# A change to a kernel

A Trainium2 kernel in raw Bass. Each change is traced through the code before it is run; then its result is given, and at the end why.

## The inputs

From the reference program:

~~~python
kernel_name = 'mk_recurrent_d4_jaxref_r8_f5cb34'
~~~

The reference program's inputs, by name, type and shape:

~~~text
L0_attn_X: float32 [2, 1024, 128]
L0_attn_Wq: float32 [2048, 128]
L0_attn_Wk: float32 [2048, 128]
L0_attn_Wv: float32 [2048, 128]
L0_attn_Wo: float32 [128, 2048]
L0_attn_lambda_q1: float32 [8, 128]
L0_attn_lambda_k1: float32 [8, 128]
L0_attn_lambda_q2: float32 [8, 128]
L0_attn_lambda_k2: float32 [8, 128]
L0_attn_rms_scale: float32 [256]
L0_ffn_w1_w: float32 [512, 128]
L0_ffn_w1_s: float32 [512]
L0_ffn_w2_w: float32 [512, 128]
L0_ffn_w2_s: float32 [512]
L0_ffn_h1_w: float32 [512, 512]
L0_ffn_h1_s: float32 [512]
L0_ffn_h2_w: float32 [512, 512]
L0_ffn_h2_s: float32 [512]
L0_ffn_w3_w: float32 [128, 512]
L0_ffn_w3_s: float32 [128]
L1_attn_W_qkv: float32 [384, 128]
L1_attn_W_o: float32 [128, 128]
L1_ffn_gate_w: float32 [8, 128]
L1_ffn_expert_w1: float32 [8, 128, 256]
L1_ffn_expert_w2: float32 [8, 256, 128]
L1_ffn_ln_gamma: float32 [128]
L1_ffn_ln_beta: float32 [128]
L2_attn_attn_circuit_params: float32 [16, 8]
L2_attn_ffn_circuit_params: float32 [16]
L2_attn_w1: float32 [512, 16]
L2_attn_b1: float32 [512]
L2_attn_w2: float32 [128, 512]
L2_attn_b2: float32 [128]
L2_attn_gamma1: float32 [128]
L2_attn_beta1: float32 [128]
L2_attn_gamma2: float32 [128]
L2_attn_beta2: float32 [128]
L2_ffn_gate_w: float32 [16, 128]
L2_ffn_Wg: float32 [16, 512, 128]
L2_ffn_Wu: float32 [16, 512, 128]
L2_ffn_Wd: float32 [16, 128, 512]
L2_ffn_Sg: float32 [256, 128]
L2_ffn_Su: float32 [256, 128]
L2_ffn_Sd: float32 [128, 256]
L3_attn_W1: float32 [128, 384]
L3_attn_b1: float32 [384]
L3_attn_W2: float32 [128, 128]
L3_attn_b2: float32 [128]
L3_ffn_kernel: float32 [128, 128]
L3_ffn_bias: float32 [128]
L3_ffn_a: float32 [128, 16]
L3_ffn_b: float32 [16, 128]
~~~

## The kernel

This version passes the check below. Parts that the changes do not touch are left out, as marked.

~~~python
import math
from contextlib import ExitStack
import numpy as np
import concourse.bass as bass
from concourse import mybir
F32 = mybir.dt.float32
F32R = mybir.dt.float32r
BF16 = mybir.dt.bfloat16
U32 = mybir.dt.uint32
I32 = mybir.dt.int32
ALU = mybir.AluOpType
ACT = mybir.ActivationFunctionType
AX = mybir.AxisListType
ADD, SUB, MUL, MAX, MIN = ALU.add, ALU.subtract, ALU.mult, ALU.max, ALU.min
T = 2048
NT = 16
# ... lines 17 to 23 left out
class Prog:
# ... lines 25 to 31 left out
    def op(self, e, fn, *after):
        t = Tok(e)
        self.q[e].append((fn, self._flat(after) + self.floor[e], t, False))
# ... lines 35 to 39 left out
    def dma(self, e, fn, *after):
# ... lines 41 to 43 left out
        mine.append(t)
        self.q[e].append((fn, self._flat(after) + self.floor[e] + prev, t, True))
# ... lines 46 to 50 left out
    def _flat(cls, xs):
        out = []
        for x in xs:
            if isinstance(x, (list, tuple)):
                out += cls._flat(x)
            elif x is not None:
                out.append(x)
        return out
    def barrier(self):
        ends = [t for t in self.last.values() if t is not None]
        for e in self.ENGINES:
            self.floor[e] = self.floor[e] + [t for t in ends]
    def emit(self, nc, ctx):
# ... lines 64 to 72 left out
        for e, d in self.dmas.items():
            for n, t in enumerate(d):
                t.sem, t.value = rings[e][n % self.NDMA], 16 * (n // self.NDMA + 1)
        block = ctx.enter_context(nc.Block())
        def run(e, eng):
            seen = {}
            for fn, after, t, is_dma in self.q[e]:
                need = {}
                for d in after:
                    k = id(d.sem)
                    if d.value > seen.get(k, 0) and d.value > need.get(k, (None, 0))[1]:
# ... lines 84 to 87 left out
                ins = fn(eng)
# ... lines 89 to 100 left out
        self.free = []
class Ring:
    def __init__(self, aps):
        self.slots = [Slot(a) for a in aps]
        self.n = 0
    def next(self):
        s = self.slots[self.n % len(self.slots)]
        self.n += 1
        return s
def f(ap):
    return ap.bitcast(F32)
LAYERS = (0, 1, 2, 3)
def make_consts():
# ... lines 114 to 133 left out
    for k, v in c.items():
        off[k] = (cols, cols + v.shape[1])
        cols += v.shape[1]
        parts.append(v)
    return off, np.ascontiguousarray(np.concatenate(parts, axis=1))
def build(nc, A, out, dbg=None):
    P = Prog()
    ctx = ExitStack()
    with ctx:
        uses = {}
        def sb(name, shape, dt=F32, where=None):
            uses[name] = uses.get(name, 0) + 1
            if uses[name] > 1:
                name = f"{name}_{uses[name]}"
            return (where or ctx).enter_context(nc.sbuf_tensor(name, shape, dt))
        PS = ctx.enter_context(nc.psum_tensor("PS", [128, 8, 512], F32))
        def bank(b, n=1):
            return PS[:, b:b + n, :].rearrange("p b c -> p (b c)")
        off, _ = make_consts()
        ncol = max(v[1] for v in off.values())
        C = sb("C", [128, ncol])
        t_c = P.dma("sp", lambda e: e.dma_start(C[:, :], A["consts"]))
        X = sb("X", [128, NT, 128])
        t_x = P.dma("sp", lambda e: e.dma_start(X[:, :, :], A["L0_attn_X"].rearrange("b (n p) d -> p (b n) d", p=128)))
        def cst(k, rows=slice(0, 128)):
# ... lines 159 to 161 left out
        P.floor["pe"].append(t_c)
        P.floor["dve"].append(t_c)
        P.floor["act"].append(t_c)
        P.floor["pool"].append(t_c)
# ... lines 166 to 170 left out
        def dve(fn, *after):
            return P.op("dve", fn, *after)
        def act(fn, *after):
            return P.op("act", fn, *after)
        def pool(fn, *after):
            return P.op("pool", fn, *after)
        def pe(fn, *after):
            return P.op("pe", fn, *after)
        def copy(e, o, i, *after):
            if e == "act":
                return P.op("act", lambda g: g.activation(o, i, ACT.Copy), *after)
            return P.op(e, lambda g: g.tensor_copy(o, i), *after)
        def tt(e, o, a, b, op, *after):
            return P.op(e, lambda g: g.tensor_tensor(o, a, b, op), *after)
        def ts(e, o, a, s1, s2, op0, op1, *after):
            if s2 is None:
                return P.op(e, lambda g: g.tensor_scalar(o, a, s1, None, op0), *after)
            return P.op(e, lambda g: g.tensor_scalar(o, a, s1, s2, op0, op1), *after)
        def stt(o, a, s, b, op0, op1, *after):
            return P.op("dve", lambda g: g.scalar_tensor_tensor(out=o, in0=a, scalar=s, in1=b, op0=op0, op1=op1),
                        *after)
        def fn(o, i, func, scale, bias, *after):
            return P.op("act", lambda g: g.activation(o, i, func, scale=scale, bias=bias), *after)
        def mm(o, l, r, start, stop, *after, skip=False):
            return P.op("pe", lambda g: g.matmul(o, l, r, start=start, stop=stop, skip_group_check=skip), *after)
        def tr(o, i, *after):
            n = i.shape[0]
            return P.op("pe", lambda g: g.transpose(o, i, ident[0:n, 0:n]), *after)
        def split(src, hi, lo, *after, ehi="act", elo="dve"):
            a = copy(ehi, hi, src, *after)
            b = tt(elo, lo, src, f(hi), SUB, a)
            return [a, b]
        def mm3(o, l, r, start, stop, *after):
            mm(o, l[0], r[0], start, False, *after)
            mm(o, l[0], r[1], False, False)
            return mm(o, l[1], r[0], False, stop)
        def rstd_of(v, r, tmp, n, eps_ap, *after):
            a = fn(tmp, v, ACT.Sqrt, 1.0, eps_ap, *after)
            return dve(lambda g: g.reciprocal(r, tmp), a)
        def stats(src, mean, var, *after):
# ... lines 211 to 213 left out
            a = tt("dve", mean, me, mo, ADD, ts_[-1])
            b = tt("dve", d, me, mo, SUB, ts_[-1])
            c = tt("dve", var, ve, vo, ADD, ts_[-1])
            a2 = ts("dve", mean, mean, 0.5, None, MUL, None, a)
            b2 = tt("dve", d, d, d, MUL, b)
            b3 = ts("dve", d, d, 0.25, None, MUL, None, b2)
            return stt(var, var, 1.0 / 128, d, MUL, ADD, c, b3, a2)
        def norm(src, dst, *after):
# ... lines 222 to 224 left out
            return [ts("dve", dst[:, i, :], src[:, i, :], mean[:, i:i + 1], r[:, i:i + 1], SUB, MUL, b)
                    for i in range(NT)]
        def to_T(src, toks, banks, sink):
            ring = Ring([bank(b) for b in banks])
            for c in range(4):
                s = ring.next()
                for j in range(4):
                    t = tr(s.ap[:, j * 128:(j + 1) * 128], src[:, 4 * c + j, :], toks[4 * c + j], s.free if j == 0 else None)
                s.free = sink(c, s.ap, t)
        def layer0():
            with ExitStack() as L:
                H, S2 = 8, 1.0 / math.sqrt(128)
                LI = 0.8 - 0.6 * math.exp(-0.3)
                xh, xl = sb("xh", [128, T], F32R, L), sb("xl", [128, T], F32R, L)
                lam_q = XNT[:, :].rearrange("p (i n) -> p i n", i=2)
                lam_k = G[:, :, :].rearrange("p (i a) d -> p i (a d)", i=2)
                lam = [lam_q[:, 0, :], lam_k[:, 0, :], lam_q[:, 1, :], lam_k[:, 1, :]]
                lm = sb("lm", [128, 4, 8], F32, L)
                nlam = lm[:, 3, :]
                tl = [P.dma("sp", lambda e, i=i, n=n: e.dma_start(
                    lam[i], A[n].rearrange("(o h) d -> o (h d)", o=1).to_broadcast([128, 1024])))
                    for i, n in enumerate(("L0_attn_lambda_q1", "L0_attn_lambda_k1", "L0_attn_lambda_q2", "L0_attn_lambda_k2"))]
                tn = norm(X, XN, t_x)
                xt = []
                def sink(c, ps, t):
                    cs = slice(512 * c, 512 * c + 512)
                    r = split(ps, xh[:, cs], xl[:, cs], t)
                    xt.extend(r)
                    return r
                to_T(XN, tn, (0, 1, 2, 3), sink)
                for i in (0, 2):
                    a = tt("dve", lam[i], lam[i], lam[i + 1], MUL, tl)
                    b = dve(lambda g, i=i: g.tensor_reduce(lm[:, i // 2, :], lam[i].rearrange("p (h d) -> p h d", h=8), AX.X, ADD), a)
                c = fn(lm[:, 0:2, :], lm[:, 0:2, :], ACT.Exp, 1.0, 0.0, b)
                d = tt("dve", nlam, lm[:, 1, :], lm[:, 0, :], SUB, c)
                t_lam = ts("dve", nlam, nlam, -LI, None, ADD, None, d)
                ST = sb("ST", [128, T], F32, L)
                with ExitStack() as K:
                    attn0(K, H, S2, LI, xh, xl, xt, nlam, t_lam, ST)
                P.barrier()
                with ExitStack() as K:
                    ffn0(K, xh, xl, ST)
            P.barrier()
        def attn0(K, H, S2, LI, xh, xl, xt, nlam, t_lam, ST):
            wraw = sb("wraw", [128, 2, 3, 256], F32, K)
            wh, wl = sb("wh", [128, 3, 256], F32R, K), sb("wl", [128, 3, 256], F32R, K)
            woraw = sb("woraw", [128, 2, 2, 128], F32, K)
            woh, wol = sb("woh", [128, 2, 128], F32R, K), sb("wol", [128, 2, 128], F32R, K)
            rms = sb("rmsv", [128, 2], F32, K)
            qh, ql = sb("qh", [128, 2, 1024], F32R, K), sb("ql", [128, 2, 1024], F32R, K)
            kh, kl = sb("kh", [128, 2, 1024], F32R, K), sb("kl", [128, 2, 1024], F32R, K)
            vh, vl = sb("vh", [128, 8, 256], F32R, K), sb("vl", [128, 8, 256], F32R, K)
            E = sb("E", [128, 2, 2, 1024], F32, K)
            D = Ring([sb(f"D{i}", [128, 1024], F32, K)[:, :] for i in range(2)])
            dth, dtl = sb("dth", [128, 2, 1024], F32R, K), sb("dtl", [128, 2, 1024], F32R, K)
            O = sb("O", [128, 8, 256], F32, K)
# ... lines 281 to 287 stand in the diff
            PJ = Slot(bank(7))
            Es = [[Slot(E[:, i, j, :]) for j in range(2)] for i in range(2)]
            DT = [Slot(i) for i in range(2)]
            t_r = P.dma("sp", lambda e: e.dma_start(rms[:, :], A["L0_attn_rms_scale"].rearrange("(c p) -> p c", p=128),
                                                    allow_slow_non_contiguous=True))
            rms_t = ts("dve", rms[:, :], rms[:, :], 1.0 - LI, None, MUL, None, t_r)
            units = [(b, h) for b in range(2) for h in range(H)]
            loads, wsplit = {}, [None, None]
            def load(u):
                h = units[u][1]
                ts_ = [P.dma("sp", lambda e, n=n, i=i: e.dma_start(wraw[:, u % 2, i, :], A[n][:, h * 256:h * 256 + 256]), wsplit[u % 2])
                       for i, n in enumerate(("WqT", "WkT", "WvT"))]
                ts_.append(P.dma("sp", lambda e: e.dma_start(
                    woraw[:, u % 2, :, :], A["WoT"][h * 256:h * 256 + 256, :].rearrange("(c p) d -> p c d", p=128)), wsplit[u % 2]))
# ... lines 302 to 440 stand in the diff
                hi, lo = sb("h" + name, shape, F32R, K), sb("l" + name, shape, F32R, K)
                d = P.dma("sp", lambda e: e.dma_start(raw[:], src))
                a = copy("pool", hi[:], raw[:], d)
                b = tt("pool", lo[:], raw[:], f(hi[:]), SUB, a)
                return (hi, lo), [a, b]
            def col(name, n):
                v = sb("c" + name, [128, n], F32, K)
                return v, P.dma("sp", lambda e: e.dma_start(v[:, :], A[name].rearrange("(c p) -> p c", p=128),
                                                            allow_slow_non_contiguous=True))
            (w1h, w1l), t1 = wload("w1", [128, 512], A["w1T"])
            (w2h, w2l), t2 = wload("w2", [128, 512], A["w2T"])
            (g1h, g1l), t3 = wload("g1", [128, 4, 512], A["h1T"].rearrange("(c p) n -> p c n", p=128))
            (g2h, g2l), t4 = wload("g2", [128, 4, 512], A["h2T"].rearrange("(c p) n -> p c n", p=128))
            (w3h, w3l), t5 = wload("w3", [128, 4, 128], A["w3T"].rearrange("(c p) n -> p c n", p=128))
            s1, d1 = col("L0_ffn_w1_s", 4)
            s2, d2 = col("L0_ffn_w2_s", 4)
            s3, d3 = col("L0_ffn_h1_s", 4)
            s4, d4 = col("L0_ffn_h2_s", 4)
            s5, d5 = col("L0_ffn_w3_s", 1)
            hb = [[(sb(f"hh{j}", [128, 4, 512], F32R, K), sb(f"hl{j}", [128, 4, 512], F32R, K)) for j in range(3)]]
            tmp = Ring([sb(f"ft{i}", [128, 512], F32, K)[:, :] for i in range(4)])
            gt = Ring([sb(f"gt{i}", [128, 512], F32, K)[:, :] for i in range(2)])
            R = Ring([bank(i) for i in range(8)])
            pend = []
            hfree = [[None] * 3, [None] * 3]
            prodT = []
            for c in range(4):
                cs = slice(512 * c, 512 * c + 512)
                b = 0
                tk = [[], [], []]
                def put(j, m, src_t, tm):
                    h_, l_ = hb[b][j]
                    a = copy("pool", h_[:, m, :], tm.ap, src_t, hfree[b][j])
                    bb = tt("dve", l_[:, m, :], tm.ap, f(h_[:, m, :]), SUB, a)
                    tm.free = [bb]
                    tk[j].extend([a, bb])
                for m in range(4):
                    ms = slice(128 * m, 128 * m + 128)
                    pa, pb_ = R.next(), R.next()
                    a = mm3(pa.ap, (w1h[:, ms], w1l[:, ms]), (xh[:, cs], xl[:, cs]), True, True, t1, pa.free)
                    bb = mm3(pb_.ap, (w2h[:, ms], w2l[:, ms]), (xh[:, cs], xl[:, cs]), True, True, t2, pb_.free)
                    tm = tmp.next()
                    s_ = fn(tm.ap, pa.ap, ACT.Silu, s1[:, m:m + 1], 0.0, a, d1, tm.free)
                    pa.free = [s_]
                    v = stt(tm.ap, pb_.ap, s2[:, m:m + 1], tm.ap, MUL, MUL, bb, s_, d2)
                    pb_.free = [v]
                    put(0, m, v, tm)
                for j, (gh, gl), sv, dd, tw in ((0, (g1h, g1l), s3, d3, t3), (1, (g2h, g2l), s4, d4, t4)):
                    hh, hl = hb[b][j]
                    for m in range(4):
                        ms = slice(128 * m, 128 * m + 128)
                        pa = R.next()
                        for k in range(4):
                            a = mm3(pa.ap, (gh[:, k, ms], gl[:, k, ms]), (hh[:, k, :], hl[:, k, :]), k == 0, k == 3,
                                    tw, tk[j], pa.free if k == 0 else None)
                        tm = tmp.next()
                        s_ = fn(tm.ap, pa.ap, ACT.Gelu, sv[:, m:m + 1], 0.0, a, dd, tm.free)
# ... lines 498 to 502 left out
                for k in range(4):
                    a = mm3(pa.ap, (w3h[:, k, :], w3l[:, k, :]), (hh[:, k, :], hl[:, k, :]), k == 0, k == 3, t5, tk[2],
# ... lines 505 to 507 left out
                s_ = fn(g_.ap, pa.ap, ACT.Silu, s5[:, 0:1], 0.0, a, d5, g_.free)
                pa.free = [s_]
                p_ = tt("dve", ST[:, cs], ST[:, cs], g_.ap, MUL, s_)
                g_.free = [p_]
                pb_ = R.next()
                for j in range(4):
                    t = tr(pb_.ap[:, 128 * j:128 * j + 128], ST[:, 512 * c + 128 * j:512 * c + 128 * j + 128], p_, pb_.free if j == 0 else None)
                r = tt("dve", X[:, 4 * c:4 * c + 4, :], X[:, 4 * c:4 * c + 4, :], pb_.ap.rearrange("p (j d) -> p j d", j=4), ADD, t)
# ... lines 516 to 523 left out
        def prep(K):
            tn = norm(X, XN, t_x)
            xh, xl = sb("xh", [128, T], F32R, K), sb("xl", [128, T], F32R, K)
            xt, xf = [], []
            def sink(c, ps, t):
                cs = slice(512 * c, 512 * c + 512)
                w = copy("act", XNT[:, cs], ps, t)
                a = copy("act", xh[:, cs], ps, t)
                b = tt("dve", xl[:, cs], XNT[:, cs], f(xh[:, cs]), SUB, a, w)
                xt.extend([a, b])
                xf.append(w)
                return [w, a]
            to_T(XN, tn, (0, 1, 2, 3), sink)
            return xh, xl, xt, xf, tn
        def layer_norm(src, dst, gam, bet, *after):
            a = norm(src, dst, *after)
            g = bc(gam[0], [128, 128, NT]).rearrange("p d n -> p n d")
            b = bc(bet[0], [128, 128, NT]).rearrange("p d n -> p n d")
            c = tt("dve", dst, dst, g, MUL, a, gam[1])
            return tt("dve", dst, dst, b, ADD, c, bet[1])
        def wsplit2(K, name, shape, src, eng="pool"):
            raw = sb("r_" + name, shape, F32, K)
            hi, lo = sb("h_" + name, shape, F32R, K), sb("l_" + name, shape, F32R, K)
            d = load(raw[:], src)
            a = copy(eng, hi[:], raw[:], d)
            b = tt(eng, lo[:], raw[:], f(hi[:]), SUB, a)
            return hi, lo, [a, b]
        def ffn1(xh, xl, xt, xf):
            with ExitStack() as K:
# ... lines 553 to 555 left out
                t_s = copy("dve", selb[:, :], cst("sel8", slice(0, 8)))
# ... lines 557 to 564 left out
                tmp = Ring([sb(f"t1_{i}", [128, 512], F32, K)[:, :] for i in range(4)])
                hh = Ring([(sb(f"hh_{i}", [128, 512], F32R, K), sb(f"hl_{i}", [128, 512], F32R, K)) for i in range(4)])
                YS = sb("YS", [128, T], F32, K)
                YT = sb("YT", [128, NT, 128], F32, K)
                ps = bank(4)[:, 0:128].rearrange("p (n e) -> p n e", e=8)
                for i in range(NT):
                    t = mm(ps[:, i, :], XNT[:, 128 * i:128 * i + 128], gw[:, :], True, True, xf, t_g)
                a = dve(lambda g: g.tensor_reduce(v[:, 0, :], ps, AX.X, MAX), t)
                a = tt("dve", lg[:], ps, bc(v[:, 0, :], [128, NT, 8]), SUB, a)
                a = fn(lg[:], lg[:], ACT.Exp, 1.0, 0.0, a)
                a = dve(lambda g: g.tensor_reduce(v[:, 1, :], lg[:], AX.X, ADD), a)
                a = dve(lambda g: g.reciprocal(v[:, 1, :], v[:, 1, :]), a)
                a = tt("dve", pr[:], lg[:], bc(v[:, 1, :], [128, NT, 8]), MUL, a)
                a = dve(lambda g: g.tensor_reduce(v[:, 2, :], pr[:], AX.X, MAX), a)
                b = ts("dve", v[:, 3, :], v[:, 2, :], 1e-8, None, ADD, None, a)
                b = dve(lambda g: g.reciprocal(v[:, 3, :], v[:, 3, :]), b)
# ... lines 581 to 584 left out
                a = dve(lambda g: g.tensor_reduce(v[:, 5, :], cd[:], AX.X, MAX), a)
                a = tt("dve", oh[:], cd[:], bc(v[:, 5, :], [128, NT, 8]), ALU.is_equal, a)
                tb = Ring([bank(5), bank(6)])
                t_oh = []
                for c in range(4):
                    s = tb.next()
                    for j in range(4):
                        t = tr(s.ap[0:8, 128 * j:128 * j + 128], oh[:, 4 * c + j, :], a, s.free if j == 0 else None)
                    s.free = [copy("act", ohT[:, 512 * c:512 * c + 512], s.ap[0:8, :], t)]
                    t_oh += s.free
                BC = Ring([bank(6), bank(7)])
                HP = Ring([bank(4), bank(5)])
                BC.slots[0].free = BC.slots[1].free = HP.slots[0].free = HP.slots[1].free = t_oh
# ... lines 598 to 600 left out
                def wload(e):
# ... lines 602 to 605 left out
                    for raw, h_, l_ in ((w1r, w1h, w1l), (w2r, w2h, w2l)):
                        a = copy("pool", h_[:, i], raw[:, i], d)
                        r += [a, tt("pool", l_[:, i], raw[:, i], f(h_[:, i]), SUB, a)]
                    wts[e] = r
                pend = []
                for e in range(8):
# ... lines 612 to 614 left out
                    for c in range(4):
                        cs = slice(512 * c, 512 * c + 512)
                        s = BC.next()
                        t = mm(s.ap, selb[:, 128 * e:128 * e + 128], ohT[:, cs], True, True, t_s, t_oh, s.free)
                        r1 = tt("dve", xmh[:, i, cs], f(xh[:, cs]), s.ap, MUL, t, xt, mfree[i])
                        r2 = tt("dve", xml[:, i, cs], f(xl[:, cs]), s.ap, MUL, t)
                        s.free = [r1, r2]
                        xm_t.append([r1, r2])
                    for c in range(4):
                        cs = slice(512 * c, 512 * c + 512)
                        for m in range(2):
                            s = HP.next()
                            ms = slice(128 * m, 128 * m + 128)
                            t = mm3(s.ap, (w1h[:, i, ms], w1l[:, i, ms]), (xmh[:, i, cs], xml[:, i, cs]), True, True, wts[e], xm_t[c], s.free)
                            tm = tmp.next()
                            g_ = fn(tm.ap, s.ap, ACT.Gelu, 1.0, 0.0, t, tm.free)
# ... lines 631 to 634 left out
                            b = tt("dve", l_, tm.ap, f(h_), SUB, a)
                            tm.free = [b]
                            pend.append((e, c, m, hb, [a, b]))
# ... lines 638 to 642 left out
                t_y = [copy("act", YS[:, 512 * c:512 * c + 512], bank(c), last) for c in range(4)]
                tb = Ring([bank(4), bank(5), bank(6), bank(7)])
                r_all = []
                for c in range(4):
                    s = tb.next()
                    for j in range(4):
                        n = 4 * c + j
                        t = tr(s.ap[:, 128 * j:128 * j + 128], YS[:, 128 * n:128 * n + 128], t_y, mfree, BC.slots[0].free, BC.slots[1].free)
                    r_all.append(tt("dve", YT[:, 4 * c:4 * c + 4, :], s.ap.rearrange("p (j d) -> p j d", j=4),
                                    bc(v[:, 4, 4 * c:4 * c + 4], [128, 4, 128]), MUL, t, t_val))
                a = layer_norm(YT[:, :, :], YT[:, :, :], gam, bet, r_all)
                fn(G[:, :, :], YT[:, :, :], ACT.Silu, 1.0, 0.0, a)
            P.barrier()
        def down1(p, w2h, w2l, wts, wfree):
            e, c, m, hb, tk = p
            i = e % 2
            t = mm3(bank(c), (w2h[:, i, m, :], w2l[:, i, m, :]), (hb.ap[0][:, :], hb.ap[1][:, :]),
# ... lines 660 to 664 left out
        def attn_small(kind, xh, xl, xt, xf):
            with ExitStack() as K:
# ... lines 667 to 677 left out
                for w in range(2):
                    for g3 in range(3):
                        for q in range(4):
                            o = lambda x: x[:, w, q, g3, :].rearrange("p (h d) -> p h d", h=4)
                            a = copy("pool", o(W4h), part(w)[:, q], t_w)
                            t_w4 += [a, tt("pool", o(W4l), part(w)[:, q], f(o(W4h)), SUB, a)]
                t_wv = [copy("dve", WV[:, :].rearrange("p (q h d) -> p q h d", q=4, h=4)[:, q], part(2)[:, q], t_w) for q in range(4)]
                if kind == 3:
# ... lines 686 to 691 left out
                    bqs = lambda w, q, lo, hi: bq[lo:hi, w, q:q + 1]
                else:
                    t_b = None
                    bqs = lambda w, q, lo, hi: 0.0
# ... lines 696 to 710 left out
                QH = Ring([sb(f"QH{i}", [128, 1024], F32R, K) for i in range(8)])
# ... lines 712 to 716 left out
                ET = Ring([sb(f"ET{i}", [128, 8, W], F32, K) for i in range(1 if kind == 3 else 2)])
                rc = sb("rc", [128, 8], F32, K)
                RS = Slot(bank(0, 2))
                CS = Ring([bank(2, 2), bank(4, 2)])
                AVB, MI = Slot(bank(6)), Slot(bank(7))
                scale = 1.0 / math.sqrt(8)
                t_v = []
                for c in range(4):
# ... lines 725 to 730 left out
                    for j in range(4):
                        if kind == 3:
                            bv = b1r.rearrange("p (h t d) -> p t h d", t=3, d=8)[:, 2]
                            MI.free.append(tt("dve", o[:, j], i4[:, j], bv, ADD, t, t_b1))
                        else:
                            MI.free.append(copy("dve", o[:, j], i4[:, j], t))
# ... lines 737 to 743 left out
                def project(n):
                    b, q = quads[n]
                    ks, qs = KS[n % 2], QS[0]
                    toks = []
                    for w, dst in ((1, ks), (0, qs)):
                        for ck in range(2):
                            cs = slice(1024 * b + 512 * ck, 1024 * b + 512 * ck + 512)
                            o = slice(512 * ck, 512 * ck + 512)
                            ps = MI.ap[0:96, :]
                            wf = lambda x: x[:, w, q, :, :].rearrange("p g c -> p (g c)")
                            t = mm3(ps, (wf(W4h), wf(W4l)), (xh[:, cs], xl[:, cs]), True, True, t_w4, xt, MI.free)
                            e1 = fn(dst.ap[0:96, o], ps, ACT.Identity, 1.0, bqs(w, q, 0, 96), t, t_b, dst.free)
                            lo, hi = (64, 96) if w == 0 else (32, 64)
                            if kind == 3:
                                e2 = stt(dst.ap[lo:hi, o], MI.ap[lo:hi, :], bqs(w, q, lo, hi), f(dst.ap[lo:hi, o]), ADD, SUB, e1)
                            else:
                                e2 = tt("dve", dst.ap[lo:hi, o], MI.ap[lo:hi, :], f(dst.ap[lo:hi, o]), SUB, e1)
                            MI.free = [e1, e2]
                            toks += [e1, e2]
                    heads = []
                    for hh in range(4):
                        s = QH.next()
                        a = ts("pool", s.ap[0:96, :], f(qs.ap[:, :]), cst("hmask")[0:96, hh:hh + 1], None, MUL, None, toks, s.free)
                        z = copy("pool", s.ap[96:128, :], zo[96:128, 0, :], t_z, s.free)
                        heads.append((s, [a, z]))
                    qs.free = [a]
                    state[n] = dict(heads=heads, ks=ks, mt=[], k_t=toks)
                def rows(n, hh):
# ... lines 772 to 776 left out
                    if kind == 3:
                        for i in range(8):
                            def step(i=i):
# ... lines 780 to 785 left out
                                m = dve(lambda g: g.tensor_reduce(MM[:, i, 96 + 8 * hh:97 + 8 * hh], RS.ap[:, 0:w], AX.X, MAX, negate=True), t, t_mm, state.get("mmfree"))
                                RS.free = [m]
                                st_["mt"].append(m)
                            steps.append(step)
                    else:
                        for i4 in range(2):
                            def step(i4=i4):
# ... lines 793 to 799 left out
                                m = dve(lambda g: g.tensor_reduce(MM[:, 4 * i4:4 * i4 + 4, 96 + 8 * hh:97 + 8 * hh].rearrange("p a b -> p (a b)"),
                                                                  RS.ap.rearrange("p (j c) -> p j c", j=4), AX.X, MAX, negate=True), t, t_mm, state.get("mmfree"))
                                RS.free = [m]
                                st_["mt"].append(m)
                            steps.append(step)
                    return steps
                def maxima(n):
                    st_ = state[n]
                    for c in range(2):
                        for j in range(4):
                            t = tr(MI.ap[:, 128 * j:128 * j + 128], MM[:, 4 * c + j, :], st_["mt"], MI.free if j == 0 else None)
                        MI.free = []
                        for hh in range(4):
                            s, tq = st_["heads"][hh]
                            o = s.ap[96:128, 512 * c:512 * c + 512]
                            x = act(lambda g, o=o, hh=hh: g.activation(o, MI.ap[96:128, :], ACT.Copy, scale=cst("hmask")[96:128, hh:hh + 1]), t)
                            MI.free.append(x)
                            tq.append(x)
                    state["mmfree"] = t
                def cols(n, hh):
# ... lines 820 to 826 left out
                    if kind == 3:
                        for j in range(8):
                            def step(j=j):
# ... lines 830 to 836 left out
                                x = fn(et.ap[:, j, 128 * j:1024], c.ap[:, 0:w], ACT.Exp, scale, 0.0, t, et.free if j == 0 else None)
# ... lines 838 to 855 left out
                    def finish():
                        h = 4 * q + hh
                        av = AVB.ap[:, 0:72].rearrange("p (i c) -> p i c", c=9)
                        for i in range(8):
# ... lines 860 to 863 left out
                            else:
                                js = [i] + [j for j in (i - 1, i + 1) if 0 <= j < 8]
                                for j in js:
                                    r = rng(j)
                                    lo, hi = max(r, 128 * i), min(r + 256, 128 * i + 128)
# ... lines 869 to 899 left out
                for c in range(4):
# ... lines 901 to 911 left out
                    sv = s.ap.rearrange("p (j d) -> p j d", j=4)
# ... lines 913 to 922 left out
        def layer1():
            with ExitStack() as K:
                xh, xl, xt, xf, _ = prep(K)
                ffn1(xh, xl, xt, xf)
                attn_small(1, xh, xl, xt, xf)
        def ffn3(xf):
            with ExitStack() as K:
# ... lines 930 to 933 left out
                bias, tb = bcast_rows(K, "L3_ffn_bias", 128)
                s8 = sb("s8", [128, 8], F32, K)
                row = sb("row", [1, 128], F32, K)
                B = bank(0)
# ... lines 938 to 964 left out
        def layer3():
            with ExitStack() as K:
                xh, xl, xt, xf, _ = prep(K)
# ... lines 968 to 978 left out
        def attn2(K, S):
            with ExitStack() as L:
# ... lines 981 to 1008 left out
                hf = None
                last = []
                for cc in range(4):
# ... lines 1012 to 1026 left out
                    hf = t
# ... lines 1028 to 1047 left out
        def ffn2(K0, S, xf, tn):
            E = 16
# ... lines 1050 to 1052 left out
            with ExitStack() as K:
# ... lines 1054 to 1060 left out
                B = bank(0)
# ... lines 1062 to 1070 left out
                S2, GT, EQ, RK2 = [sb(n, [128, 2, 128], F32, K) for n in ("S2", "GT", "EQ", "RK2")]
# ... lines 1072 to 1117 left out
                sv = B[:, 0:256].rearrange("p (t e) -> p t e", e=16)
# ... lines 1119 to 1124 left out
                lo_ = sb("slo", [128, NT, 16], F32, K)
# ... lines 1126 to 1137 left out
                IX, WT = sb("IX", [128, 32], U32, K), sb("WT", [128, 32], F32, K)
# ... lines 1139 to 1178 left out
                def expert(e, xg, gts, w_t):
# ... lines 1180 to 1205 left out
                    a = [act(lambda g, hf=hf: g.activation(eo.ap[:, hf, :], OUTB.ap[:, 128 * hf:128 * hf + 128], ACT.Copy,
                                                           scale=WT[:, 2 * e + hf:2 * e + hf + 1]), t, w_t, eo.free) for hf in range(2)]
# ... lines 1208 to 1228 left out
                for c in range(4):
                    cs = slice(512 * c, 512 * c + 512)
# ... lines 1231 to 1254 left out
        def layer2():
            with ExitStack() as K:
                S = sb("S2br", [128, NT, 128], F32, K)
# ... lines 1258 to 1270 left out
        end = P.dma("sp", lambda e: e.dma_start(out.rearrange("b (n p) d -> p (b n) d", p=128), X[:, :, :]))
# ... lines 1272 to 1300 left out
~~~

## The check

Each version is built for the chip and then run in the instruction-level simulator with its race detector on. The run must end, and the outputs must be finite and agree with the reference within bounds. A version can fail by a data race, a semaphore race, a deadlock, NaN or inf, wrong values, a read of memory that it has not written, or a refusal by the build. The simulator fills memory that was never written with NaN and refuses most reads of bytes that still belong to an earlier tile.

## Change 1, to the kernel above

~~~diff
--- before.py
+++ after.py
@@ -281,7 +281,7 @@
             oth, otl = sb("oth", [128, 2, 1024], F32R, K), sb("otl", [128, 2, 1024], F32R, K)
             sq = sb("sq", [128, 256], F32, K)
             sc = sb("sc", [128, 12, 8], F32, K)
-            nm, ss = sb("nm", [128, 2, 8], F32, K), sb("ss", [128, 2, 8], F32, K)
+            nm, ss = sb("nm", [128, 2, 8], F32, K), sb("ss", [128, 2, 2, 8], F32, K)
             S = [Slot(bank(0, 2)), Slot(bank(2, 2))]
             TB = Ring([bank(4), bank(5)])
             OB = Slot(bank(6)[:, 0:256])
@@ -302,139 +302,185 @@
                 loads[u] = ts_
             load(0)
             load(1)
-            proj_end = None
-            out_end = None
-            for u, (b, h) in enumerate(units):
-                x0 = b * 1024
-                a = copy("act", wh[:, :, :], wraw[:, u % 2, :, :], loads[u], proj_end)
-                w_t = [tt("dve", wl[:, :, :], wraw[:, u % 2, :, :], f(wh[:, :, :]), SUB, a, proj_end)]
-                wo_s = [ts("dve", woraw[:, u % 2, c, :], woraw[:, u % 2, c, :], rms[:, c:c + 1], None, MUL, None, loads[u], rms_t)
-                        for c in range(2)]
-                a2 = copy("act", woh[:, :, :], woraw[:, u % 2, :, :], wo_s, out_end)
-                wo_t = tt("dve", wol[:, :, :], woraw[:, u % 2, :, :], f(woh[:, :, :]), SUB, a2, out_end)
-                wsplit[u % 2] = [w_t, wo_t]
+            NG = 8 * len(units)
+            w_t, wo_t, qk_t, v_t, dts, ds, e_t, o_free, ot_t = {}, {}, {}, {}, {}, {}, {}, {}, {}
+            av_end, sc_end, f_t, fac_t = {}, {}, {}, {}
+            PB = Ring([None] * 3)
+            PB.slots = [PJ, TB.slots[0], TB.slots[1]]
+            def weights(u):
+                a = copy("act", wh[:, :, :], wraw[:, u % 2, :, :], loads[u], v_t.get((u - 1, "end")))
+                b = tt("pool", wl[:, :, :], wraw[:, u % 2, :, :], f(wh[:, :, :]), SUB, a)
+                w_t[u] = [a, b]
+            def out_weights(u):
+                wr = woraw[:, u % 2, :, :]
+                c = [ts("pool", woraw[:, u % 2, c, :], woraw[:, u % 2, c, :], rms[:, c:c + 1], None, MUL, None, loads[u], rms_t)
+                     for c in range(2)]
+                a = copy("pool", woh[:, :, :], wr, c, ot_t.get((u - 1, "end")))
+                b = tt("pool", wol[:, :, :], wr, f(woh[:, :, :]), SUB, a)
+                wo_t[u] = [a, b]
+                wsplit[u % 2] = [w_t[u], b]
                 if u + 2 < len(units):
                     load(u + 2)
-                w_t = w_t + [a]
-                wo_t = [a2, wo_t]
-                pb = Ring([bank(7), bank(4), bank(5)])
-                pb.slots[0].free, pb.slots[1].free, pb.slots[2].free = PJ.free, TB.slots[0].free, TB.slots[1].free
-                qk_t, v_t = [], []
-                for wi, (dh_, dl_), scl in ((0, (qh, ql), S2), (1, (kh, kl), 1.0)):
-                    for half in range(2):
-                        for ck in range(2):
-                            s = pb.next()
-                            cs = slice(x0 + 512 * ck, x0 + 512 * ck + 512)
-                            ws = slice(128 * half, 128 * half + 128)
-                            t = mm3(s.ap, (wh[:, wi, ws], wl[:, wi, ws]), (xh[:, cs], xl[:, cs]), True, True,
-                                    w_t, xt, s.free)
-                            o = slice(512 * ck, 512 * ck + 512)
-                            hi, lo = dh_[:, half, o], dl_[:, half, o]
-                            e1 = fn(hi, s.ap, ACT.Identity, scl, 0.0, t)
-                            e2 = stt(lo, s.ap, scl, f(hi), MUL, SUB, e1)
-                            s.free = [e1, e2]
-                            qk_t += [e1, e2]
-                for kt in range(8):
-                    s = pb.next()
-                    cs = slice(x0 + 128 * kt, x0 + 128 * kt + 128)
-                    t = mm3(s.ap[:, 0:256], (xh[:, cs], xl[:, cs]), (wh[:, 2, :], wl[:, 2, :]), True, True, s.free)
-                    r = split(s.ap[:, 0:256], vh[:, kt, :], vl[:, kt, :], t)
-                    s.free = r
-                    v_t += r
-                proj_end = t
-                PJ.free, TB.slots[0].free, TB.slots[1].free = [x.free for x in pb.slots]
-                dts = {}
-                mx_t, e_t = {}, {}
-                def scores(i, half):
-                    s = S[half]
-                    for ck in range(2):
-                        t = mm3(s.ap[:, 512 * ck:512 * ck + 512],
-                                (qh[:, half, 128 * i:128 * i + 128], ql[:, half, 128 * i:128 * i + 128]),
-                                (kh[:, half, 512 * ck:512 * ck + 512], kl[:, half, 512 * ck:512 * ck + 512]),
-                                True, True, qk_t if i == 0 else None, s.free if ck == 0 else None)
-                    m = dve(lambda g: g.tensor_reduce(nm[:, half, i:i + 1], s.ap, AX.X, MAX, negate=True), t)
-                    es = Es[i % 2][half]
-                    x = act(lambda g: g.activation(es.ap, s.ap, ACT.Exp, bias=nm[:, half, i:i + 1], scale=1.0,
-                                                   accum_out=ss[:, half, i:i + 1]), m, es.free)
-                    s.free = [x]
-                    e_t[i, half] = x
-                def combine(i):
-                    r = sc[:, 0, i:i + 1]
-                    a = dve(lambda g: g.reciprocal(r, ss[:, 1, i:i + 1]), e_t[i, 1])
-                    c = stt(sc[:, 1, i:i + 1], r, nlam[:, h:h + 1], ss[:, 0, i:i + 1], MUL, MUL, a, e_t[i, 0], t_lam)
-                    d = D.next()
-                    t = stt(d.ap, Es[i % 2][1].ap, sc[:, 1, i:i + 1], Es[i % 2][0].ap, MUL, ADD, c, d.free)
-                    Es[i % 2][0].free = Es[i % 2][1].free = [t]
-                    return d, t
-                def turn(i, d, dt_):
-                    dst = DT[i % 2]
-                    toks = []
-                    for g4 in range(2):
-                        s = TB.next()
-                        for j in range(4):
-                            blk = 4 * g4 + j
-                            t = tr(s.ap[:, 128 * j:128 * j + 128], d.ap[:, 128 * blk:128 * blk + 128], dt_, s.free if j == 0 else None)
-                        cs = slice(512 * g4, 512 * g4 + 512)
-                        r = split(s.ap, dth[:, i % 2, cs], dtl[:, i % 2, cs], t, dst.free)
-                        s.free = r
-                        toks.append(r)
-                    d.free = [t]
-                    dts[i] = toks
-                def av(i):
-                    for kt in range(8):
-                        cs = slice(128 * kt, 128 * kt + 128)
-                        t = mm3(OB.ap, (dth[:, i % 2, cs], dtl[:, i % 2, cs]), (vh[:, kt, :], vl[:, kt, :]),
-                                kt == 0, kt == 7, dts[i][kt // 4], v_t if i == 0 else None, OB.free if kt == 0 else None)
-                    DT[i % 2].free = [t]
-                    a = act(lambda g: g.activation(O[:, i, :], OB.ap, ACT.Copy), t, out_end)
-                    c = act(lambda g: g.activation(sq[:, :], O[:, i, :], ACT.Square, accum_out=sc[:, 2, i:i + 1]), a)
+            def project(u, wi, half, ck):
+                hi_, lo_, scl = ((qh, ql, S2), (kh, kl, 1.0))[wi]
+                x0 = 1024 * units[u][0]
+                s = PB.next()
+                cs = slice(x0 + 512 * ck, x0 + 512 * ck + 512)
+                ws = slice(128 * half, 128 * half + 128)
+                t = mm3(s.ap, (wh[:, wi, ws], wl[:, wi, ws]), (xh[:, cs], xl[:, cs]), True, True, w_t[u], xt, s.free)
+                o = slice(512 * ck, 512 * ck + 512)
+                hi, lo = hi_[:, half, o], lo_[:, half, o]
+                e1 = fn(hi, s.ap, ACT.Identity, scl, 0.0, t, sc_end.get(8 * u - 1))
+                e2 = stt(lo, s.ap, scl, f(hi), MUL, SUB, e1)
+                s.free = [e1, e2]
+                qk_t[u, wi, half, ck] = [e1, e2]
+            def values(u, kt):
+                x0 = 1024 * units[u][0]
+                s = PB.next()
+                cs = slice(x0 + 128 * kt, x0 + 128 * kt + 128)
+                t = mm3(s.ap[:, 0:256], (xh[:, cs], xl[:, cs]), (wh[:, 2, :], wl[:, 2, :]), True, True, w_t[u], xt, s.free)
+                s.free = v_t[u, kt] = split(s.ap[:, 0:256], vh[:, kt, :], vl[:, kt, :], t, av_end.get(8 * u - 1))
+                v_t[u, "end"] = t
+            def scores(g, half):
+                u, i = divmod(g, 8)
+                s = S[half]
+                par = u % 2
+                for ck in range(2):
+                    t = mm3(s.ap[:, 512 * ck:512 * ck + 512],
+                            (qh[:, half, 128 * i:128 * i + 128], ql[:, half, 128 * i:128 * i + 128]),
+                            (kh[:, half, 512 * ck:512 * ck + 512], kl[:, half, 512 * ck:512 * ck + 512]),
+                            True, True, qk_t[u, 0, half, i // 4], qk_t[u, 1, half, ck], s.free if ck == 0 else None)
+                sc_end[g] = t
+                m = dve(lambda e: e.tensor_reduce(nm[:, half, i:i + 1], s.ap, AX.X, MAX, negate=True), t)
+                es = Es[g % 2][half]
+                x = act(lambda e: e.activation(es.ap, s.ap, ACT.Exp, bias=nm[:, half, i:i + 1], scale=1.0,
+                                               accum_out=ss[:, par, half, i:i + 1]), m, es.free)
+                s.free = [x]
+                e_t[g, half] = x
+            def ratio(g):
+                u, i = divmod(g, 8)
+                h, par = units[u][1], u % 2
+                r, rn = sc[:, 0, i:i + 1], sc[:, 8, i:i + 1]
+                a = dve(lambda e: e.reciprocal(r, ss[:, par, 1, i:i + 1]), e_t[g, 1])
+                b = ts("pool", rn, r, nlam[:, h:h + 1], None, MUL, None, a, t_lam)
+                c_t[g] = act(lambda e: e.activation(sc[:, 1, i:i + 1], ss[:, par, 0, i:i + 1], ACT.Copy, scale=rn), b, e_t[g, 0])
+            c_t = {}
+            def combine(g):
+                u, i = divmod(g, 8)
+                h, par = units[u][1], u % 2
+                c = c_t[g]
+                d = D.next()
+                t = stt(d.ap, Es[g % 2][1].ap, sc[:, 1, i:i + 1], Es[g % 2][0].ap, MUL, ADD, c, d.free)
+                Es[g % 2][0].free = Es[g % 2][1].free = [t]
+                ds[g] = (d, t)
+                dts[g] = []
+            def turn(g, g4):
+                d, t0 = ds[g]
+                dst = DT[g % 2]
+                s = TB.next()
+                for j in range(4):
+                    blk = 4 * g4 + j
+                    t = tr(s.ap[:, 128 * j:128 * j + 128], d.ap[:, 128 * blk:128 * blk + 128], t0, s.free if j == 0 else None)
+                cs = slice(512 * g4, 512 * g4 + 512)
+                hi, lo = dth[:, g % 2, cs], dtl[:, g % 2, cs]
+                a = copy("act", hi, s.ap, t, dst.free)
+                d.free = [t]
+                def low():
+                    s.free = [a, tt("dve", lo, s.ap, f(hi), SUB, a)]
+                    dts[g].append(s.free)
+                return low
+            def av(g, hf):
+                u, i = divmod(g, 8)
+                for kt in range(4 * hf, 4 * hf + 4):
+                    cs = slice(128 * kt, 128 * kt + 128)
+                    t = mm3(OB.ap, (dth[:, g % 2, cs], dtl[:, g % 2, cs]), (vh[:, kt, :], vl[:, kt, :]),
+                            kt == 0, kt == 7, dts[g][hf], v_t[u, kt], OB.free if kt == 0 else None)
+                if hf:
+                    DT[g % 2].free = [t]
+                    av_end[g] = t
+            def gather(g):
+                    u, i = divmod(g, 8)
+                    t = av_end[g]
+                    a = act(lambda e: e.activation(O[:, i, :], OB.ap, ACT.Copy), t, o_free.get((u - 1, i)))
                     OB.free = [a]
-                    return c
-                ds = {}
-                for i in range(10):
-                    if i < 8:
-                        scores(i, 0)
-                    if i >= 2:
-                        lo = av(i - 2)
-                    if i < 8:
-                        scores(i, 1)
-                    if 1 <= i <= 8:
-                        turn(i - 1, *ds[i - 1])
-                    if i < 8:
-                        ds[i] = combine(i)
+                    f_t[g] = act(lambda e: e.activation(sq[:, :], O[:, i, :], ACT.Square, accum_out=sc[:, 2, i:i + 1]), a)
+            def factors(u):
                 r1, ms, rs, fs = sc[:, 3, :], sc[:, 4, :], sc[:, 5, :], sc[:, 6, :]
-                a = dve(lambda g: g.reciprocal(r1, ss[:, 0, :]), lo)
+                a = dve(lambda e: e.reciprocal(r1, ss[:, u % 2, 0, :]), f_t[8 * u + 7])
                 c = tt("dve", ms, sc[:, 2, :], r1, MUL, a)
                 c = tt("dve", ms, ms, r1, MUL, c)
                 c = fn(sc[:, 7, :], ms, ACT.Sqrt, 1.0 / 256, epsT, c)
-                c = dve(lambda g: g.reciprocal(rs, sc[:, 7, :]), c)
-                c = tt("dve", fs, rs, r1, MUL, c)
-                ot_t = []
-                oth_ = oth[:, :, :].rearrange("p c (a n) -> p a c n", a=4)
-                otl_ = otl[:, :, :].rearrange("p c (a n) -> p a c n", a=4)
-                for i2 in range(4):
-                    s = TB.next()
-                    for j in range(2):
-                        i = 2 * i2 + j
-                        o = ts("dve", O[:, i, :], O[:, i, :], sc[:, 6, i:i + 1], None, MUL, None, c)
-                        for cc in range(2):
-                            t = tr(s.ap[:, 256 * cc + 128 * j:256 * cc + 128 * j + 128], O[:, i, 128 * cc:128 * cc + 128], o, s.free)
-                    sv = s.ap.rearrange("p (c n) -> p c n", c=2)
-                    r = split(sv, oth_[:, i2, :, :], otl_[:, i2, :, :], t, out_end)
-                    s.free = r
-                    ot_t += r
-                for ck in range(2):
-                    cs = slice(512 * ck, 512 * ck + 512)
-                    mm3(PJ.ap, (woh[:, 0, :], wol[:, 0, :]), (oth[:, 0, cs], otl[:, 0, cs]), True, False, wo_t, ot_t, PJ.free)
-                    t = mm3(PJ.ap, (woh[:, 1, :], wol[:, 1, :]), (oth[:, 1, cs], otl[:, 1, cs]), False, True)
-                    dst = ST[:, x0 + 512 * ck:x0 + 512 * ck + 512]
-                    if h == 0:
-                        r = copy("dve", dst, PJ.ap, t)
-                    else:
-                        r = tt("dve", dst, dst, PJ.ap, ADD, t)
-                    PJ.free = [r]
-                out_end = t
-                last_av = t
+                c = dve(lambda e: e.reciprocal(rs, sc[:, 7, :]), c)
+                return tt("dve", fs, rs, r1, MUL, c)
+            oth_ = oth[:, :, :].rearrange("p c (a n) -> p a c n", a=4)
+            otl_ = otl[:, :, :].rearrange("p c (a n) -> p a c n", a=4)
+            def turn_out(u, i2):
+                s = PJ
+                fr = s.free
+                for j in range(2):
+                    i = 2 * i2 + j
+                    o = ts("dve", O[:, i, :], O[:, i, :], sc[:, 6, i:i + 1], None, MUL, None, fac_t[u])
+                    for cc in range(2):
+                        t = tr(s.ap[:, 256 * cc + 128 * j:256 * cc + 128 * j + 128], O[:, i, 128 * cc:128 * cc + 128], o, fr)
+                    o_free[u, i] = t
+                sv = s.ap.rearrange("p (c n) -> p c n", c=2)
+                s.free = ot_t[u, i2] = split(sv, oth_[:, i2, :, :], otl_[:, i2, :, :], t, ot_t.get((u - 1, "end")))
+            def out_proj(u, ck):
+                b, h = units[u]
+                cs = slice(512 * ck, 512 * ck + 512)
+                ot = [ot_t[u, 2 * ck], ot_t[u, 2 * ck + 1]]
+                mm3(PJ.ap, (woh[:, 0, :], wol[:, 0, :]), (oth[:, 0, cs], otl[:, 0, cs]), True, False, wo_t[u], ot, PJ.free)
+                t = mm3(PJ.ap, (woh[:, 1, :], wol[:, 1, :]), (oth[:, 1, cs], otl[:, 1, cs]), False, True)
+                dst = ST[:, 1024 * b + 512 * ck:1024 * b + 512 * ck + 512]
+                PJ.free = [copy("dve", dst, PJ.ap, t) if h == 0 else tt("dve", dst, dst, PJ.ap, ADD, t)]
+                ot_t[u, "end"] = t
+            weights(0)
+            low = None
+            for g in range(NG + 8):
+                u, i = divmod(g, 8)
+                live = g < NG
+                if i == 0 and live:
+                    for a in ((1, 1, 0), (1, 1, 1), (0, 1, 0)):
+                        project(u, *a)
+                if 0 <= g - 1 < NG:
+                    combine(g - 1)
+                if low is not None:
+                    low()
+                    low = None
+                if live:
+                    scores(g, 1)
+                if i >= 2 and u >= 1 and i <= 5:
+                    turn_out(u - 1, i - 2)
+                if 0 <= g - 2 < NG:
+                    av(g - 2, 0)
+                if 0 <= g - 1 < NG:
+                    turn(g - 1, 0)()
+                if i == 0 and live:
+                    for a in ((1, 0, 0), (1, 0, 1), (0, 0, 0)):
+                        project(u, *a)
+                if live:
+                    scores(g, 0)
+                    ratio(g)
+                if 0 <= g - 2 < NG:
+                    av(g - 2, 1)
+                if 0 <= g - 1 < NG:
+                    low = turn(g - 1, 1)
+                if 0 <= g - 2 < NG:
+                    gather(g - 2)
+                if i == 0 and live:
+                    for a in ((0, 0, 1), (0, 1, 1)):
+                        project(u, *a)
+                if i == 1 and live:
+                    for kt in range(8):
+                        values(u, kt)
+                if i == 1 and u >= 1:
+                    fac_t[u - 1] = factors(u - 1)
+                if i == 0 and u >= 1:
+                    out_weights(u - 1)
+                if i == 3 and u + 1 < len(units):
+                    weights(u + 1)
+                if i in (6, 7) and u >= 1:
+                    out_proj(u - 1, i - 6)
         def ffn0(K, xh, xl, ST):
             def wload(name, shape, src):
                 raw = sb("r" + name, shape, F32, K)
~~~

### Trace

1. The hunks in order.
   - Hunk 1: `ss` grows from [128,2,8] to [128,2,2,8], 64 more bytes per partition.
   - Hunk 2, bookkeeping: token dictionaries are keyed by `g` or `u`. `PB` is a ring whose slots are the Slot objects `PJ` (bank 7), `TB.slots[0]` (bank 4) and `TB.slots[1]` (bank 5).
   - `weights` and `out_weights` touch `wraw`, `woraw`, `wh`, `wl`, `woh`, `wol`, with several operations moved to Pool.
   - `project` and `values` touch `qh/ql/kh/kl`, `vh/vl` and banks 7, 4, 5.
   - `scores`, `ratio`, `combine` touch banks 0-3, `nm`, `ss`, `sc` rows 0, 1, 8, `E` and `D`.
   - `turn` touches banks 4 and 5, `dth/dtl`, and returns a deferred `low`. `av` and `gather` touch bank 6, `O`, `sq` and `sc` row 2.
   - `factors`, `turn_out`, `out_proj` touch `sc` rows 3-7, `O`, `oth/otl`, bank 7 and `ST`.
   - The driver loop runs 136 trips over all 16 units.

2. Weights: can `wh` be overwritten while it is being read? `weights(u+1)` runs at i=3 and its copy waits on `v_t.get((u - 1, "end"))`, which under its own numbering is the last `values(u,7)` matmul. The `wl` subtraction waits on that copy. The Trainium skill (TensorE page) states that matmuls complete in program order, so the last value matmul also covers the eight projections. For the raw loads, `load(1)` precedes the loop and `out_weights(0)` at g=8 issues `load(2)`, waiting on `[w_t[0], b]`. `weights(2)` is at g=11. The loads exist in time and their overwrites are ordered.

3. Operand legality: Pool sees only `wraw`, `woraw`, `wh`, `woh`, `rms`, `sc` and `nlam`, all SBUF. `rn` is `sc[:, 8, i:i+1]` inside a 12-row tensor, written by Pool before ACT reads it as `scale`. `c_t` is bound before `ratio` is first called. The 64-byte growth needs no sum. No operand here violates Pool's ban on PSUM.

4. Projection keys at g=0: the first three calls fill keys (0,1,1,0), (0,1,1,1), (0,0,1,0). `scores(0,1)` reads `qk_t[0,0,1,0]` and `qk_t[0,1,1,ck]`. The next three fill half 0 before `scores(0,0)`. The last two fill q chunk 1, used from i=4. At g=8 the `hi` write waits on `sc_end.get(7)`, set by `scores(7,0)`, the later call of that trip. The keys and the reuse of q and k hold.

5. Statistics: can `ss` be replaced before `factors` reads it? Unit u uses parity u%2. `factors(u)` runs at i=1 of u+1, and unit u+2 rewrites that parity after its ACT exponentials wait on DVE maxima queued behind `factors`. For `sc` row 2, `gather(8u)` waits on `o_free[(u-1,0)]`. That is set by `turn_out(u-1,0)` in the same trip, earlier, behind `fac_t`. The last factors, `factors(15)` at g=129, follow `gather(127)` in that trip. These orders close.

6. Ring contents: which slot does each caller get? Every trip from g=1 calls `TB.next()` twice, so `turn(.,0)` always gets bank 4 and `turn(.,1)` always bank 5. `PB` counts separately. Trip g=0 makes 8 projections, n=0..7, and no turn. n%3 maps to bank 7, 4, 5. So n=2 and n=5 use bank 5, and n=5 leaves `TB.slots[1].free = [e1, e2]` of `project(0,0,0,0)`, the sixth call.

7. Sharing the Slot objects carries `free` across both rings only if every user updates it before the other ring hands out the slot. `turn` does this:
   `a = copy("act", hi, s.ap, t, dst.free)` and then, only within `low`, `s.free = [a, tt("dve", lo, s.ap, f(hi), SUB, a)]`.
   The first half is closed at once by `turn(g - 1, 0)()`. The second half is kept: `low = turn(g - 1, 1)`, and `low()` is called in the next trip. Does any `PB.next()` fall between?

8. Trip g=1, by hand. `combine(0)`; `low` is None; `scores(1,1)`. `turn(0,0)()` uses bank 4 and updates its `free`. `scores(1,0)`, `ratio(1)`. `low = turn(0,1)`: PE transposes four blocks into bank 5, waiting on the n=5 tokens, and ACT queues `a`, reading bank 5 after `t`. Slot bank 5 still has `free` equal to the n=5 tokens. `av(-1,..)` and `gather(-1)` are skipped. Then `i == 1` runs `values(0,0)` with n=8, and 8%3=2, which is bank 5.

9. What does `values(0,0)` wait on? `mm3(... w_t[u], xt, s.free)`: weights, the transposed input, and the n=5 tokens. None is `a`. PE reaches the matmul straight after the transposes and writes bank 5 columns 0-255 while ACT's `a` reads columns 0-511 of bank 5. `t` orders `a` after the transposes only. No other PE instruction between them waits on ACT. Nothing orders this read against this write. The PSUM page of the Trainium skill says a TensorE write and a ScalarE access in the same bank and quadrant at once collide, and the hardware does not arbitrate.

10. The deferred subtraction is also damaged. n=11 and n=14 use bank 5 too, so at g=2 `low()` reads `s.ap` after the three value matmuls have overwritten part of the transposes. `dtl` would then hold value products minus `hi`, and `low()` also replaces the slot's `free`. This is wrong data even if `a` happens to finish early.

11. Is it isolated? At g=8, `low = turn(7,1)` is followed by projections n=22 and n=23. 22%3=1 is bank 4, closed by the immediate `low`. 23%3=2 is bank 5, so `project(1,0,1,1)` writes it with the stale token again. At g=9, `values` restarts at n=24 and reaches bank 5 at n=26. The gap recurs per unit.

12. Remaining path: `turn_out` updates `PJ.free` immediately with both split tokens, and `out_proj` waits on `PJ.free` and on two `ot_t` entries covering its 512 columns. `oth` is overwritten after `ot_t[(u-1,"end")]`. Bank 7 stays ordered.

13. Weighing: the first fault met is at g=1, the unordered ACT read of bank 5 against the PE write by `values(0,0)`, present on every schedule because no wait exists. Wrong `dtl` values follow from the same stale `free`, but they appear only in outputs. The forecast is that the race detector reports a conflict on PSUM bank 5.

Verdict before the run: it fails with a data race (chance of passing: 3 in 100).

### Result

The version failed with a data race.

~~~text
PsumBankConflict: PSUM bank conflict (core 0): Activation READ(PS) and the earlier PE WRITE(PS) both use PSUM bank 5, partitions 0-31, and nothing orders them: the earlier instruction is PE instruction #75 and engine Activation is only synchronized with PE instructions through #72.
Prior Instruction I-152 :  PE Matmult out=[dt.float32@PS_set+2560:[[4096, 128], [1, 256]]] in=[dt.float32r@wh_set+512:[[768, 128], [1, 256]], dt.float32r@xl_set:[[2048, 128], [1, 128]]] start_tensor_calc=False stop_tensor_calc=True tile_size=(128, 128) tile_position=(0, 0)  update:S[s_pe]++1
Current Instruction I-16277 : ACT Activation wait:S[s_pe]>=18 out=[dt.float32r@dth_set+512:[[2048, 128], [1, 512]]] in=[dt.float32@PS_set+2560:[[4096, 128], [1, 512]], 0, 1, 0] func=ActivationFunctionType.Copy  update:S[s_act]++1
~~~

## Trying a fix

Steps 8 and 9 found it: PE #75 is the third matmul of `values(0,0)`, Activation #16277 is `turn(0,1)`'s copy, ordered only through PE #72. `low()` must precede every `PB.next()`, including the projections opening g=8, where n=17 takes bank 5 while g=7's `low` is pending.

~~~diff
--- before.py
+++ after.py
@@ -440,4 +440,7 @@
                 u, i = divmod(g, 8)
                 live = g < NG
+                if low is not None:
+                    low()
+                    low = None
                 if i == 0 and live:
                     for a in ((1, 1, 0), (1, 1, 1), (0, 1, 0)):
@@ -445,7 +448,4 @@
                 if 0 <= g - 1 < NG:
                     combine(g - 1)
-                if low is not None:
-                    low()
-                    low = None
                 if live:
                     scores(g, 1)
@@ -468,4 +468,7 @@
                 if 0 <= g - 2 < NG:
                     gather(g - 2)
+                if i < 2 and low is not None:
+                    low()
+                    low = None
                 if i == 0 and live:
                     for a in ((0, 0, 1), (0, 1, 1)):
~~~

Each bank 5 handout in trips with i of 0 or 1 now finds `free` naming both the ACT copy and the DVE subtraction. Other trips keep the deferral. `dts[g]` still receives its halves in order, and every wait names an operation already queued, so no deadlock is added. No space is added by the patch. The remaining risk is a second race hidden among the regrouped statistics or weight buffers, whose printed orders close when followed by hand. Chance of passing: 88 in 100.

The patched version passed the check.

The pass confirms that the three hunks together close the fault; none was run alone, and nothing was run on a chip. The patch cures it. It ends the deferral within the trip at i of 0 and 1, keeps it elsewhere, and puts the pending `low()` before `combine` in every trip. "Each bank 5 handout" is false: n=20 finds n=17's `[e1, e2]`. "Activation #16277" is instruction I-16277, not an engine count. "every `PB.next()`" is too wide: only a hand-out of bank 5 while `low` is pending needs it, such as n=8, 11, 14, 17, 23 and 26.

## Why change 1 failed

A slot's `free` must cover every reader of its last contents that the next writer is not already ordered after (by other tokens, an earlier wait or a barrier), by naming that reader or an operation whose completion proves it done, before any ring that shares the slot hands it out. The rule comes from the code: in `attn0`, beside the tokens of its own inputs, the next writer waits only on that list.

The kernel before the change set `s.free = r` at once in `turn`, and handed the lists between its rings before and after each unit's projections and values.

A chip would be harmed too: the Trainium skill's PSUM page says that a TensorE write and a ScalarE read in one bank and quadrant are not arbitrated.

The trace in hindsight. Steps 7 to 9 decided it. Step 6 is false in "Every trip from g=1 calls `TB.next()` twice": turns need g-1<128, so it holds only for g=1 to 128. The slot parity it draws is unaffected. Step 3 is false in "Pool sees only": the list omits `wl` and `wol`, which Pool writes. Both are SBUF tensors, so its conclusion stands. Step 11 recounts n=22, 23 and 26 correctly but omits n=17, which the moved block covers. The second fault in step 10, a subtraction after the bank is overwritten, is gone in the patched version, since `low()` is issued before any later use of bank 5 through `PB`. No run shows that fault by itself.

To carry over. When two rings share Slot objects and one user defers its update of `free`, list every `next()` call of either ring, and every direct use of the slot, between the hand-out and the update, across the trip boundary as well.
